# Conditioned grouped convolution followed by a seven-product block matmul with gated LoRA

A Trainium2 kernel in raw Bass, and a series of changes to it. Each change is traced through the code, then its result is given.

The kernel runs a grouped convolution per sample on the PE, adds a per-sample context bias on the DVE, and feeds the result into a block matrix product made of seven phases of 16 products each, with gated LoRA terms. Operands are split into a high and a low part, by ACT and DVE respectively, and each product is three matmuls over these parts. SP carries most loads and stores, Pool loads and stores further weight blocks through `g`, and PSUM holds `acc` for the products and `cps` for convolutions and transposes. Each engine has its own instruction stream, unrolled in Python, and buffers are reused heavily. Only hand-placed semaphores and the order within each stream order the work.

## The inputs

The reference program's inputs, by name, type and shape:

~~~text
x: float32 [32, 128, 2048]
cond_128: float32 [32, 128]
fside_S_0: float32 [128]
L0_cond_weight: float32 [128, 32, 9]
L0_cond_c_weight: float32 [128, 128]
L0_ffn_gate: float32 [8, 16]
L0_ffn_kernel: float32 [2048, 2048]
L0_ffn_bias: float32 [2048]
L0_ffn_lora_A: float32 [16, 32, 2048]
L0_ffn_lora_B: float32 [16, 2048, 32]
L0_ffn_lora_A_shared: float32 [32, 2048]
L0_ffn_lora_B_shared: float32 [2048, 32]
~~~

## The kernel

This version passes the check below. Parts that the changes do not touch are left out, as marked.

~~~python
from contextlib import ExitStack
import concourse.bass as bass
from concourse import mybir
F32 = mybir.dt.float32
F32R = mybir.dt.float32r
ALU = mybir.AluOpType
AX_X = mybir.AxisListType.X
P = 128
NS, CH, L = 32, 128, 2048
GR, TAPS = 4, 9
GC = CH // GR
S4 = 4
WIN = 16
HALF = L // 2
NCH = WIN // 2
XW = P + 2
NB, RANK, NL = 8, 32, 16
R2 = 2 * RANK
R8 = P // NL
RK = RANK // R8
NP = NS // 2
SLOTS = 11
NU = 7 * NP
NV = NS
LORA_PHASES = (1, 4, 5, 6)
AX_PHASES = (0, 1, 3, 4)
EARLY_SPLIT = {5: 0, 8: 1, 11: 2}
STAGE_AT = {2: (0,), 3: (1,), 4: (2, 3), 6: (4,), 9: (5,), 12: (6,)}
FORM_AT = {u: ((u - 2, 0), (u - 2, 1)) for u in range(2, 6)} | {u: ((u // 2 + 1, u % 2),) for u in range(6, 14)}
TAPS_OF = [(2, 1, 1, 0, 12, 0), (5, 0, 2, 0, 4, 12), (3, 2, 1, 0, 12, 4), (1, 0, 1, 4, 12, 0), (4, 3, 1, 0, 8, 8),
           (0, 3, 0, 8, 12, 0)]
GROUPS = (2, 0, 3, 1)
def build(nc, x, cond, conv_bias, conv_w, c_weight, gate, W, ffn_bias, lora_A, lora_B, lora_As, lora_Bs, out):
    def dram(name, shape, dt=F32):
        return nc.dram_tensor(name, shape, dt, kind="Internal").ap()
# ... lines 36 to 48 left out
    with ExitStack() as ctx:
        def sb(name, shape, dt=F32):
            return ctx.enter_context(nc.sbuf_tensor(name, shape, dt))
        def sem(name):
            return ctx.enter_context(nc.semaphore(name))
# ... lines 54 to 81 left out
        G = sb("G", [P, NB, R8])
        acc = ctx.enter_context(nc.psum_tensor("acc", [P, 2, 2, 512], F32))
        cps = ctx.enter_context(nc.psum_tensor("cps", [P, 4, 512], F32))
# ... lines 85 to 87 left out
        T_SRC = [B11, B21, T6_d, T7_d, T4_d, T5_d, B22]
# ... lines 89 to 142 left out
        cw_hi_ready = sem("cw_hi_ready")
        cw_lo_ready = sem("cw_lo_ready")
        edge_zero = sem("edge_zero")
        gexp_ready = sem("gexp_ready")
        rep_ready = sem("rep_ready")
        gcol_done = sem("gcol_done")
        gcol_ready = sem("gcol_ready")
        g_ready = sem("g_ready")
        ctxt_done = sem("ctxt_done")
        ctxt_ready = sem("ctxt_ready")
        ctx_done = sem("ctx_done")
        ctx_ready = sem("ctx_ready")
        ctx_out = sem("ctx_out")
        rows_ready = sem("rows_ready")
        ctx_spread = sem("ctx_spread")
        ctx_copied = sem("ctx_copied")
        y0_hi = sem("y0_hi")
        y0_lo = sem("y0_lo")
        as_done = sem("as_done")
        as_copied = sem("as_copied")
        bs_done = sem("bs_done")
        bs_copied = sem("bs_copied")
        bs_out = sem("bs_out")
        ones_zero = sem("ones_zero")
        ones_ready = sem("ones_ready")
        btwo_zero = sem("btwo_zero")
        bias_in = sem("bias_in")
        bias_hi_ready = sem("bias_hi_ready")
        bias_ready = sem("bias_ready")
        lb_raw_in = sem("lb_raw_in")
        lb_perm = sem("lb_perm")
# ... lines 174 to 243 left out
        def x_split_wait(eng, v):
            if v == 0:
                eng.wait_ge(x0_lo, GR)
            else:
                eng.wait_ge(x_lo_ready, 2 * v)
        def has_conv(u):
            return u < NU and u // NP in (0, 2)
        def conv_index(u):
            return u % NP + (NP if u // NP == 2 else 0)
        def conv_sample(v):
            return 2 * (v % NP) + v // NP
        def y_index(u):
            return u - NP if u // NP == 1 else u - 2 * NP
        def diff_index(u):
            return (NP if u // NP == 6 else 0) + u % NP
        def lora_index(u):
            return LORA_PHASES.index(u // NP) * NP + u % NP
        def ax_index(u):
            return AX_PHASES.index(u // NP) * NP + u % NP
        def final_index(u):
            return (NP if u // NP == 4 else 0) + u % NP
        def part_index(u):
            return (NP if u // NP == 3 else 0) + u % NP
        def b_index(u):
            return lora_index(u) // 2
        def in_lora(u):
            return 0 <= u < NU and u // NP in LORA_PHASES
        def in_ax(u):
            return 0 <= u < NU and u // NP in AX_PHASES
        def early(u):
            return 0 <= u < NU and u // NP in (0, 2, 3)
        block = ctx.enter_context(nc.Block())
        @block.sync
        def _(sp):
            def load_x(v):
                if v == 1:
                    sp.wait_ge(q0_act, GR)
                    sp.wait_ge(q0_dve, GR)
                else:
                    sp.wait_ge(xq_act, v - 1)
                    sp.wait_ge(xq_dve, v - 1)
                if v == NP:
                    sp.wait_ge(bias_ready, 1)
                sp.dma_start(x_raw[:], x[conv_sample(v)]).then_inc(x_in, 16)
            def load_ctx(v):
                if v >= 2:
                    sp.wait_ge(y_evac, 4 * (v - 1))
                n = conv_sample(v)
                sp.dma_start(ctx_bias[:, v % 2, :], ctx_d[n:n + 1, :].to_broadcast([P, CH])).then_inc(cb_in[v % 2], 16)
            def load_lora_A(k):
                if k == 1:
                    sp.wait_ge(as_done, 1)
                elif k >= 2:
                    sp.wait_ge(amix_done, 4)
                sp.dma_start(la_raw[k % 2], lora_A[:, k * R8:(k + 1) * R8, :]).then_inc(la_in[k], 16)
            def load_lora_B(q):
                sp.dma_start(lora_B_raw.rearrange("p (n r) -> p n r", r=RANK),
                             lora_B.rearrange("n (q p) r -> q p n r", p=P)[q]).then_inc(lb_raw_in, 16)
            def load_t(f, c):
                k = NCH * f + c
                if k >= 4:
                    sp.wait_ge(w_lo_ready, k - 3)
                if f == 2 and c == 0:
                    sp.wait_ge(form_out, 64 * NCH)
                sp.dma_start(st[:, k % 4], T_SRC[f][c]).then_inc(t_in[k % 4], 16)
            def load_a(u):
                f, b = u // NP, u % NP // 2
                if ax_index(u) >= 1:
                    sp.wait_ge(a_lo_ready, ax_index(u) // 2)
                if f in (0, 1) and b == 0:
                    sp.wait_ge(amix_out[f], 16 * 2)
                sp.dma_start(a_raw[:], mixed_A[1 if f in (1, 4) else 0][:, b].rearrange("p k n -> p (k n)")
                             ).then_inc(a_in, 16)
# ... lines 317 to 346 left out
            def load_stage(u):
                f, p, b = u // NP, u % NP, u % 2
                sp.wait_ge(stage_out[b], 16 * (u // 2))
                if f == 6:
                    sp.wait_ge(u4_out[p % 2], 16 * (p // 2 + 1))
                src = {1: E1_d, 2: E1_d, 3: U2_d, 4: U3_d, 5: U3_d, 6: U4_d}[f]
                sp.dma_start(stage[b], src[p]).then_inc(stage_in[b], 16)
# ... lines 354 to 383 left out
            def load_bias(half):
                if half == 0:
                    sp.wait_ge(xq_act, NP - 1)
                    sp.wait_ge(xq_dve, NP - 1)
                else:
                    sp.wait_ge(diff_ready, NP)
                row = ffn_bias.rearrange("(a m) -> a m", a=1)[:, half * HALF:(half + 1) * HALF]
                for rows in (R2, R2 + RANK):
                    sp.dma_start(x_raw[rows:rows + 1, 0:HALF], row).then_inc(bias_in, 16)
            def load_a11(u):
                p = u % NP
                if p < 2:
                    sp.wait_ge(yc_out[0], 16 * NP)
                    sp.wait_ge(y_lo_ready, 2 * NP - 1 + p)
                else:
                    sp.wait_ge(s2_ready, p - 1)
                sp.dma_start(a11_buf[p % 2], A11_d[p]).then_inc(a1_in[p % 2], 16)
# ... lines 401 to 409 left out
            def store_mixed_A(i, h):
                sp.wait_ge(aturn_copied, 4 * i + 2 * h + 2)
                sp.dma_start(mixed_A[h][:, :, 2 * i:2 * i + 2, :].rearrange("p b k n -> p b (k n)"),
                             a_stage[h].rearrange("p (b k) n -> p b (k n)", b=NB)).then_inc(amix_out[h], 16)
            def store_part(u):
                sp.wait_ge(ax_ready, ax_index(u) + 1)
                sp.dma_start((part_1 if u // NP == 0 else part_2)[u % NP], ax[:]).then_inc(part_out, 16)
            def store_y(v):
                sp.wait_ge(y_evac, 4 * (v + 1))
                for i, dst in enumerate((A11_d, A12_d) if v < NP else (A21_d, A22_d)):
                    sp.dma_start(dst[v % NP], g[:, i]).then_inc(yc_out[i], 16)
# ... lines 421 to 441 left out
            store_mixed_A(0, 1)
            sp.wait_ge(aturn_done, 4)
            load_lora_B(0)
            load_x(3)
# ... lines 446 to 449 left out
            for u in range(1, NU):
# ... lines 451 to 457 left out
                if f == 2:
                    for i, (ready, buf, dst) in enumerate(((s1_ready, s1_buf, S1_d), (s2_ready, s2_buf, S2_d))):
                        sp.wait_ge(ready, p + 1)
                        sp.dma_start(dst[p], buf).then_inc(s_out[i], 16)
                for w in {3 * NP - 2: (), 3 * NP - 1: (3 * NP, 3 * NP + 1)}.get(u, (u + 2,)):
# ... lines 463 to 499 left out
                if u == NP - 1:
                    sp.wait_ge(y_lo_ready, NP)
                    sp.wait_ge(yc_out[0], 16 * NP)
                    sp.dma_start(Bs_raw.rearrange("p (k r) -> p k r", r=RANK),
# ... lines 504 to 548 left out
                if f + 1 < 7 and p == NP - 1:
                    load_t(f + 1, NCH - 1)
            store_stage(NU - 1)
            for b in range(2):
                sp.wait_ge(stage_out[b], 16 * (NU // 2))
                sp.wait_ge(u4_out[b], 16 * (NP // 2))
        @block.gpsimd
        def _(pool):
            V = nc.gpsimd
            V.memset(ident[:], 0.0).then_inc(id_ready, 1)
            pool.wait_ge(id_ready, 1)
            V.affine_select(out=ident[:], in_=ident[:], compare_op=ALU.not_equal, fill=1.0, base=0,
                            pattern=[[-1, P]], channel_multiplier=1).then_inc(id_ready, 1)
            for j in range(NCH):
                if j == 0:
                    pool.wait_ge(amix_done, 2 * 4)
                    pool.wait_ge(x_in, 16 * 4)
                else:
                    pool.wait_ge(form_out, 64 * j)
                for i, quarter in enumerate((B11, B12, B21, B22)):
                    V.dma_start(g[:, 2 + i], quarter[j]).then_inc(form_in, 16)
                for i, (buf, dst) in enumerate(((5, T7_d), (3, T5_d), (2, T6_d), (4, T4_d))):
                    pool.wait_ge(form_done, 4 * j + i + 1)
                    V.dma_start(dst[j], g[:, buf]).then_inc(form_out, 16)
        @block.scalar
        def _(act):
            A = nc.scalar
            def split_t(f, c):
                k = NCH * f + c
                act.wait_ge(t_in[k % 4], 16 * (k // 4 + 1))
                if f >= 2 and c < 3:
                    act.wait_ge(main_done, NP * (f - 1))
                if f >= 1 and c >= 3:
                    act.wait_ge(w_used, 5 * (f - 1) + c - 2)
                A.copy(w_hi[:, k % SLOTS], st[:, k % 4]).then_inc(w_hi_ready, 1)
            def x_rearrange_one(gr, r):
                return A.copy(x_q[r * GC:(r + 1) * GC, gr, :, 1:1 + P],
                              x_raw[gr * GC:(gr + 1) * GC, r:L:S4].rearrange("p (w j) -> p j w", j=S4))
            def x_rearrange(v):
                act.wait_ge(x_in, 16 * (v + 1))
                x_split_wait(act, v - 1)
                for gr in range(2):
                    for r in range(S4):
                        ins = x_rearrange_one(gr, r)
                ins.then_inc(xq_act, 1)
            def x_split_half(i):
                A.copy(x_hi[:, 2 * i:2 * i + 2], x_q[:, 2 * i:2 * i + 2]).then_inc(x_hi_ready, 1)
            def x_split(v):
                act.wait_ge(xq_act, v)
                act.wait_ge(xq_dve, v)
                act.wait_ge(conv_done, 4 * v)
                for i in range(2):
                    x_split_half(i)
            def y_hi(u):
                f, b = u // NP, u % 2
                if u >= 2:
                    act.wait_ge(main_done, u - 1)
                    if in_ax(u - 2):
                        act.wait_ge(ax_done, ax_index(u - 2) + 1)
                if f == 0:
                    act.wait_ge(y_evac, 4 * (u + 1))
                    src = g[:, 0]
                elif f == 2:
                    act.wait_ge(s2_ready, u % NP + 1)
                    src = s2_buf
                elif f in (3, 6):
                    act.wait_ge(diff_ready, diff_index(u) + 1)
                    src = y_in_buf[b]
                else:
                    act.wait_ge(y_in[b], 16 * (y_index(u) // 2 + 1))
                    src = y_in_buf[b]
                A.copy(y_buf[b][:, :, 0, :], src.rearrange("p (k o) -> p k o", o=P)).then_inc(y_hi_ready, 1)
            def a_split(u):
                f, p = u // NP, u % NP
                a = ax_index(u)
                if a >= 1:
                    act.wait_ge(ax_done, a)
                if p == 0:
                    if f == 0:
                        act.wait_ge(as_copied, 1)
                    A.copy(a_parts[:, :, RANK:R2], as_sb[:, 1 if f in (1, 4) else 0]).then_inc(as_hi_ready, 1)
                act.wait_ge(a_in, 16 * (a // 2 + 1))
                A.copy(a_parts[:, :, 0:RANK].rearrange("p c (k r) -> p c k r", k=RK), a_in_order).then_inc(a_hi_ready, 1)
            def b_split(u):
                n = lora_index(u)
                act.wait_ge(b_in, 32 * (n // 2 + 1))
                act.wait_ge(bsh_in, {1: 32, 4: 64, 5: 96, 6: 96}[u // NP])
                if n >= 1:
                    act.wait_ge(lora_done, n)
                A.copy(b_hi[:], b_raw[:]).then_inc(b_hi_ready, 1)
            def bias_hi(half):
                act.wait_ge(bias_in, 32 * (half + 1))
                if half == 0:
                    act.wait_ge(btwo_zero, 1)
                else:
                    act.wait_ge(lora_done, 2 * NP)
                A.copy(b_two[R2:R2 + 1, :], x_raw[R2:R2 + 1, 0:HALF])
                A.copy(b_two[R2 + RANK:R2 + RANK + 1, :], x_raw[R2 + RANK:R2 + RANK + 1, 0:HALF]).then_inc(bias_hi_ready, 1)
            def rearrange_0(i, rows):
                gr = GROUPS[i]
                for r in rows:
                    ins = A.copy(x_q[r * GC:(r + 1) * GC, gr, :, 1:1 + P],
                                 x_raw[gr * GC:(gr + 1) * GC, r:L:S4].rearrange("p (w j) -> p j w", j=S4))
                return ins
            def split_0(i):
                act.wait_ge(q0_act, i + 1)
                act.wait_ge(q0_dve, i + 1)
                A.copy(x_hi[:, GROUPS[i]], x_q[:, GROUPS[i]]).then_inc(x0_hi, 1)
            def perm_lora_B(q):
                act.wait_ge(lb_raw_in, 16 * (q + 1))
                if q == 0:
                    act.wait_ge(ctx_out, 16)
                else:
                    act.wait_ge(bmix_out, 16 * q)
                A.copy(lora_B_perm.rearrange("p k (n r) -> p k n r", r=R8),
                       lora_B_raw.rearrange("p (n k r) -> p k n r", k=RK, r=R8)).then_inc(lb_perm, 1)
            def copy_turn(q):
                act.wait_ge(bt_done, q + 1)
                A.copy(b_turn, cps[:, 0, :]).then_inc(bt_ready, 1)
            def copy_mixed_A(n):
                act.wait_ge(amix_done, n + 1)
                if n == 0:
                    act.wait_ge(ctxt_done, 1)
                elif n == 1:
                    act.wait_ge(ctx_out, 16)
                elif n < 4:
                    act.wait_ge(aturn_done, n - 1)
                elif n == 4:
                    act.wait_ge(w_lo_ready, NCH)
                A.copy(mixed[n].rearrange("p (t w) -> p t w", t=4),
                       acc[:, 1, n % 2, :].rearrange("p (w t) -> p t w", t=4)).then_inc(amix_copied, 1)
            def copy_ax(a):
                act.wait_ge(ax_done, a + 1)
                if a >= 1:
                    act.wait_ge(ax_ready, a)
                else:
                    act.wait_ge(ones_ready, 2)
                A.copy(ax_tmp[0:R2, :], ax_ps[R2:P, :])
                A.copy(ax_tmp[R2:P, :], ax_ps[0:R2, :]).then_inc(ax_upper, 1)
            act.dma_start(b_raw[:, 0:GC * TAPS], conv_w.rearrange("o i k -> o (i k)")).then_inc(conv_w_in, 16)
            act.dma_start(x_raw[:], x[0]).then_inc(x_in, 16)
            for c in range(4):
                act.dma_start(st[:, c], B11[c]).then_inc(t_in[c], 16)
            for d in range(3):
                act.wait_ge(cwt_done, d + 1)
                A.copy(cw_hi[:, :, 2 - d].rearrange("p g (s o) -> p s g o", s=S4),
                       cps[:, d, :].rearrange("p (s g o) -> p s g o", s=S4, g=GR)).then_inc(cw_hi_ready, 1)
            act.wait_ge(x_in, 16)
            act.wait_ge(edge_zero, 2)
            rearrange_0(0, (3,)).then_inc(q0_act, 1)
            rearrange_0(1, (2,))
            split_0(0)
            rearrange_0(1, (3,)).then_inc(q0_act, 1)
            split_0(1)
            rearrange_0(2, (3,)).then_inc(q0_act, 1)
            split_0(2)
            rearrange_0(3, (2, 3)).then_inc(q0_act, 1)
            split_0(3)
            for c in range(4):
                split_t(0, c)
            act.wait_ge(y_evac, 4)
            for h, ready in enumerate((y0_hi, y_hi_ready)):
                A.copy(y_buf[0][:, 4 * h:4 * h + 4, 0, :], g[:, 0, h * 512:(h + 1) * 512].rearrange("p (k o) -> p k o", o=P)
                       ).then_inc(ready, 1)
            act.wait_ge(x_in, 16 * 2)
            x_split_wait(act, 0)
            x_rearrange_one(0, 0)
            x_rearrange_one(0, 1)
            split_t(0, 4)
            x_rearrange_one(0, 2)
            split_t(0, 5)
            x_rearrange_one(0, 3)
            x_rearrange_one(1, 0)
            split_t(0, 6)
            x_rearrange_one(1, 1)
            split_t(0, 7)
            x_rearrange_one(1, 2)
            copy_mixed_A(0)
            x_rearrange_one(1, 3).then_inc(xq_act, 1)
            copy_mixed_A(1)
            act.wait_ge(xq_act, 1)
            act.wait_ge(xq_dve, 1)
            act.wait_ge(conv_done, 4)
            x_split_half(0)
            copy_mixed_A(2)
            x_split_half(1)
            copy_mixed_A(3)
            x_rearrange(2)
            copy_mixed_A(4)
            act.wait_ge(xq_act, 2)
            act.wait_ge(xq_dve, 2)
            act.wait_ge(conv_done, 4 * 2)
            x_split_half(0)
            copy_mixed_A(5)
            x_split_half(1)
            copy_mixed_A(6)
            y_hi(1)
            copy_mixed_A(7)
            perm_lora_B(0)
            copy_turn(0)
            for u in range(1, NU):
                f, p = u // NP, u % NP
                pu, pf = u - 1, (u - 1) // NP
                if pf == 0:
                    act.wait_ge(main_done, u)
                    if pu >= 2:
                        act.wait_ge(stage_out[pu % 2], 16 * (pu // 2))
                    else:
                        act.wait_ge(amix_out[pu % 2], 16 * 2)
                    A.copy(stage[pu % 2], acc_flat[pu % 2]).then_inc(evac_act, 1)
                if in_lora(pu) and pu % 2 == 0:
                    b_split(pu)
                if f in AX_PHASES and p % 2 == 0:
                    a_split(u)
# ... lines 763 to 782 left out
                if u == NP - 1:
                    act.wait_ge(bs_done, 1)
                    A.copy(Bs_out, cps[:, 3, :]).then_inc(bs_copied, 1)
                if u in (NP - 1, 5 * NP):
                    bias_hi(0 if u == NP - 1 else 1)
                if f in (1, 4):
# ... lines 789 to 796 left out
                    A.copy(ax_hl[:, u % 2, 0, :], ax[:])
                    A.copy(ax_hl[0:R2, u % 2, 1, :], ax[0:R2, :]).then_inc(ax_hi_ready, 1)
                if f == 4:
                    act.wait_ge(axd_ready, p + 1)
                    if p >= 1:
                        act.wait_ge(axd_out, 16 * p)
                    A.copy(axd_hl[:, 0, :], ax_diff[:])
                    A.copy(axd_hl[0:R2, 1, :], ax_diff[0:R2, :]).then_inc(axd_hi_ready, 1)
                if f + 1 < 7 and p in EARLY_SPLIT:
                    split_t(f + 1, EARLY_SPLIT[p])
# ... lines 807 to 810 left out
        def _(dve):
            V = nc.vector
            def split_t(f, c):
                k = NCH * f + c
                dve.wait_ge(w_hi_ready, k + 1)
                V.tensor_tensor(w_lo[:, k % SLOTS], st[:, k % 4], w_hi[:, k % SLOTS].bitcast(F32), ALU.subtract
                                ).then_inc(w_lo_ready, 1)
            def x_rearrange(v):
                dve.wait_ge(x_in, 16 * (v + 1))
                x_split_wait(dve, v - 1)
                for gr in range(2, GR):
                    for r in range(S4):
                        ins = V.tensor_copy(x_q[r * GC:(r + 1) * GC, gr, :, 1:1 + P],
                                            x_raw[gr * GC:(gr + 1) * GC, r:L:S4].rearrange("p (w j) -> p j w", j=S4))
                ins.then_inc(xq_dve, 1)
            def x_split_half(v, i):
                dve.wait_ge(x_hi_ready, 2 * (v - 1) + i + 1)
                V.tensor_tensor(x_lo[:, 2 * i:2 * i + 2], x_q[:, 2 * i:2 * i + 2],
                                x_hi[:, 2 * i:2 * i + 2].bitcast(F32), ALU.subtract).then_inc(x_lo_ready, 1)
            def x_split(v):
                for i in range(2):
                    x_split_half(v, i)
            def y_group(v, i):
                gr = GROUPS[i]
                dve.wait_ge(conv_done, 4 * v + i + 1)
                V.tensor_tensor(y_conv[:, :, gr * GC:(gr + 1) * GC], cps[:, gr, :].rearrange("p (t o) -> p t o", o=GC),
                                ctx_bias[:, v % 2, gr * GC:(gr + 1) * GC].unsqueeze(1).to_broadcast([P, WIN, GC]),
                                ALU.add).then_inc(y_evac, 1)
            def y_evacuate(v):
                if v >= 2:
                    dve.wait_ge(cb_in[v % 2], 16 * (v // 2))
                if v >= 1:
# ... lines 843 to 846 left out
                    if v <= NP:
                        dve.wait_ge(y_lo_ready, v)
                    else:
                        dve.wait_ge(s1_ready, v - NP)
                for i in range(GR):
                    y_group(v, i)
            def sums(u):
                p = u % NP
                dve.wait_ge(y_evac, 4 * (NP + p + 1))
                if p >= 1:
                    dve.wait_ge(s_out[0], 16 * p)
# ... lines 858 to 862 left out
                if p >= 1:
                    dve.wait_ge(s_out[1], 16 * p)
                    dve.wait_ge(y_lo_ready, u)
                else:
                    dve.wait_ge(b_lo_ready, NP // 2)
                V.tensor_tensor(s2_buf, s1_buf, a11_buf[p % 2], ALU.subtract).then_inc(s2_ready, 1)
            def difference(u):
                b = u % 2
                dve.wait_ge(y_in[b], 16 * (y_index(u) // 2 + 1))
                dve.wait_ge(other_in[b], 16 * (diff_index(u) // 2 + 1))
                V.tensor_tensor(y_in_buf[b], y_in_buf[b], other[b], ALU.subtract).then_inc(diff_ready, 1)
# ... lines 874 to 883 left out
            def y_lo(u):
                f, b = u // NP, u % 2
                src = g[:, 0] if f == 0 else s2_buf if f == 2 else y_in_buf[b]
                dve.wait_ge(y_hi_ready, u + 1)
                V.tensor_tensor(y_buf[b][:, :, 1, :], src.rearrange("p (k o) -> p k o", o=P),
                                y_buf[b][:, :, 0, :].bitcast(F32), ALU.subtract).then_inc(y_lo_ready, 1)
            def a_split(u):
                f, p = u // NP, u % NP
# ... lines 892 to 899 left out
            def b_split(u):
                dve.wait_ge(b_hi_ready, b_index(u) + 1)
                V.tensor_tensor(b_two[0:R2, :], b_raw[0:R2, :], b_hi[0:R2, :].bitcast(F32), ALU.subtract
                                ).then_inc(b_lo_ready, 1)
            def bias_lo(half):
                dve.wait_ge(bias_hi_ready, half + 1)
                row = slice(R2 + RANK, R2 + RANK + 1)
                V.tensor_tensor(b_two[row, :], x_raw[row, 0:HALF], b_two[row, :].bitcast(F32), ALU.subtract
                                ).then_inc(bias_ready, 1)
            def pre_add(u):
                b, n = u % 2, lora_index(u)
                dve.wait_ge(stage_in[b], 16 * ((u - NP) // 2 + 1))
                dve.wait_ge(xres_in[b], 16 * (n // 2 + 1))
                V.tensor_tensor(stage[b], stage[b], xres[b], ALU.add).then_inc(pre_added, 1)
# ... lines 914 to 949 left out
            V.memset(wpad, 0.0).then_inc(wpad_zero, 1)
            V.memset(x_q[:, :, :, 0:1], 0.0).then_inc(edge_zero, 1)
            V.memset(x_q[:, :, :, XW - 1:XW], 0.0).then_inc(edge_zero, 1)
            for buf in (ax_prev, ax_diff):
                V.memset(buf[:], 0.0).then_inc(gpair_zero, 1)
# ... lines 955 to 968 left out
            def rearrange_0(i, rows):
                gr = GROUPS[i]
                for r in rows:
                    ins = V.tensor_copy(x_q[r * GC:(r + 1) * GC, gr, :, 1:1 + P],
                                        x_raw[gr * GC:(gr + 1) * GC, r:L:S4].rearrange("p (w j) -> p j w", j=S4))
                ins.then_inc(q0_dve, 1)
            def split_0(i):
                gr = GROUPS[i]
                dve.wait_ge(x0_hi, i + 1)
                V.tensor_tensor(x_lo[:, gr], x_q[:, gr], x_hi[:, gr].bitcast(F32), ALU.subtract).then_inc(x0_lo, 1)
            def copy_turned_A(n):
                i, j = divmod(n, 4)
                h, c0 = j // 2, j % 2 * 4
                dve.wait_ge(aturn_done, n + 1)
                if i == 1 and j % 2 == 0:
                    dve.wait_ge(amix_out[h], 16)
                V.tensor_copy(a_stage[h][:, :, c0 * R8:(c0 + 4) * R8].rearrange("p q (c r) -> p q c r", c=4),
                              cps[:, GROUPS[j], :].rearrange("p (c q r) -> p q c r", c=4, r=R8)).then_inc(aturn_copied, 1)
            def copy_mixed_B(q):
                dve.wait_ge(bmix_done, q + 1)
                V.tensor_copy(b_stage, cps[0:NB * R8, 1, :]).then_inc(bmix_copied, 1)
            dve.wait_ge(x_in, 16)
            rearrange_0(0, (0, 1, 2))
            rearrange_0(1, (0, 1))
            split_0(0)
            dve.wait_ge(ctxt_done, 1)
            V.tensor_copy(cwT, acc[:, 0, 0, 0:CH]).then_inc(ctxt_ready, 1)
            V.tensor_copy(condT, acc[:, 0, 0, CH:CH + NS]).then_inc(ctxt_ready, 1)
            V.tensor_copy(gate_exp.rearrange("b (n r) -> b n r", r=R8),
                          gate_sb[:].unsqueeze(2).to_broadcast([NB, NL, R8])).then_inc(gexp_ready, 1)
            split_0(1)
            rearrange_0(2, (0, 1, 2))
            dve.wait_ge(ctx_done, 1)
            V.tensor_tensor(ctx_sum, acc[0:NS, 1, 0, 0:CH], bias_bc, ALU.add).then_inc(ctx_ready, 1)
            rearrange_0(3, (0, 1))
            split_0(2)
            dve.wait_ge(ctx_spread, 1)
            V.tensor_copy(ctx_bias[:].rearrange("p v o -> p (v o)"), acc[:, 0, 0, 256:512]).then_inc(ctx_copied, 1)
            dve.wait_ge(gcol_done, 1)
            V.tensor_copy(gate_col[:], acc[:, 0, 1, 0:NB]).then_inc(gcol_ready, 1)
            dve.wait_ge(ctx_copied, 1)
            y_group(0, 0)
            split_0(3)
            y_group(0, 1)
            split_t(0, 0)
            y_group(0, 2)
            y_group(0, 3)
            split_t(0, 1)
            for h, (ready, done) in enumerate(((y0_hi, y0_lo), (y_hi_ready, y_lo_ready))):
                dve.wait_ge(ready, 1)
                V.tensor_tensor(y_buf[0][:, 4 * h:4 * h + 4, 1, :],
                                g[:, 0, h * 512:(h + 1) * 512].rearrange("p (k o) -> p k o", o=P),
                                y_buf[0][:, 4 * h:4 * h + 4, 0, :].bitcast(F32), ALU.subtract).then_inc(done, 1)
            for c in range(2, 7):
                split_t(0, c)
            dve.wait_ge(gcol_ready, 1)
            dve.wait_ge(rep_ready, 1)
            dve.wait_ge(gpair_zero, 2)
            for i, dst in enumerate((G[:], gate_pair[0][:, :, 0, :], gate_pair[1][:, :, 1, :])):
                V.tensor_tensor(dst, gate_col[:].unsqueeze(2).to_broadcast([P, NB, R8]),
                                rep[:].unsqueeze(1).to_broadcast([P, NB, R8]), ALU.mult).then_inc(g_ready, 1)
            split_t(0, 7)
            dve.wait_ge(as_done, 1)
            V.tensor_copy(as_sb[:].rearrange("p h k r -> p (h k r)"), acc[:, 1, 1, :]).then_inc(as_copied, 1)
            x_rearrange(1)
            copy_turned_A(0)
            x_split_half(1, 0)
            copy_turned_A(1)
            x_split_half(1, 1)
            copy_turned_A(2)
            copy_turned_A(3)
# ... lines 1040 to 1125 left out
        def _(pe):
            T = nc.tensor
            def conv(v):
                for i, gr in enumerate(GROUPS):
                    if v == 0:
                        pe.wait_ge(x0_lo, i + 1)
                        if i == 0:
                            pe.wait_ge(cw_lo_ready, 3)
                    elif i == 0:
                        pe.wait_ge(x_lo_ready, 2 * v)
                        pe.wait_ge(y_evac, 4 * v)
                        if v == NP:
                            pe.wait_ge(bs_copied, 1)
                    if v < NP:
                        if v in (1, 2):
                            pe.wait_ge(aturn_copied, 4 * (v - 1) + i + 1)
                        if i == 1 and v >= 2:
                            pe.wait_ge(bt_ready, v - 1)
                        if i == 0 and v >= 3:
                            pe.wait_ge(ax_ready, v - 1)
                        if i == 3 and v >= 2:
                            pe.wait_ge(bmix_copied, v - 1)
                    elif v in (NP, NP + 1) and i == 0:
                        pe.wait_ge(ax_ready, NP + v - 1)
                    n = 0
                    for _, row, col, k0, k1, t0 in TAPS_OF:
                        for xs, ws in ((x_hi, 0), (x_hi, 1), (x_lo, 0)):
                            ins = T.matmul(cps[:, gr, t0 * GC:(t0 + k1 - k0) * GC], xs[:, gr, row, col:col + P],
                                           cw_strip[ws][:, gr, k0 * GC:k1 * GC], start=(n == 0), stop=(n == 17))
                            n += 1
                    ins.then_inc(conv_done, 1)
                    if v == 0 and i == 0:
                        pe.wait_ge(ctxt_ready, 2)
                        T.matmul(acc[0:NS, 1, 0, 0:CH], condT, cwT, start=True, stop=True).then_inc(ctx_done, 1)
                        pe.wait_ge(gexp_ready, 1)
                        T.matmul(acc[:, 0, 1, 0:NB], gate_exp, ident[0:NB, 0:NB], start=True, stop=True
                                 ).then_inc(gcol_done, 1)
                    if v == 0 and i == 1:
                        pe.wait_ge(rows_ready, 2)
                        pe.wait_ge(ctx_ready, 1)
                        for j in range(2):
                            ins = T.matmul(acc[:, 0, 0, 256 + j * CH:256 + (j + 1) * CH], one_row[j], ctx_sum,
                                           start=True, stop=True)
                        ins.then_inc(ctx_spread, 1)
# ... lines 1170 to 1183 left out
            def ax_part(u):
# ... lines 1185 to 1188 left out
                if u < NP:
                    pe.wait_ge(y_evac, min(4 * max(u + 1, 2) + 1, 4 * NP))
                elif u == 2 * NP - 1:
                    pe.wait_ge(y_evac, 4 * NP + 1)
                for c in range(NCH):
                    ins = T.matmul(ax_ps, a_parts[:, c, :], y_buf[b][:, c].rearrange("p h r -> p (h r)"),
                                   start=(c == 0), stop=(c == NCH - 1))
                ins.then_inc(ax_done, 1)
            def turn_lora_B(q):
                pe.wait_ge(lb_perm, q + 1)
                if q == 0:
                    pe.wait_ge(aturn_copied, 6)
                pe.wait_ge(y_evac, min(4 * max(q + 2, 2), 4 * NP))
                for k4 in range(RK):
                    ins = T.transpose(cps[:, 0, k4 * P:(k4 + 1) * P], lora_B_perm[:, k4, :], ident[:])
                ins.then_inc(bt_done, 1)
            def mix_B(q):
                pe.wait_ge(bt_ready, q + 1)
                if q == 0:
                    pe.wait_ge(aturn_copied, 8)
                T.matmul(cps[0:NB * R8, 1, :], G[:].rearrange("p b r -> p (b r)"), b_turn, start=True, stop=True
                         ).then_inc(bmix_done, 1)
            def mix_A(n):
                i, j = divmod(n, 4)
                if n == 0:
                    pe.wait_ge(g_ready, 3)
                    pe.wait_ge(ctx_ready, 1)
                if n >= 2:
                    pe.wait_ge(amix_copied, n - 1)
                if n == 1:
                    pe.wait_ge(as_copied, 1)
                for k in range(2):
                    pe.wait_ge(la_in[2 * i + k], 16)
                    ins = T.matmul(acc[:, 1, n % 2, :], (ax_prev, ax_diff)[k][:],
                                   la_raw[k].rearrange("p (w t) -> p w t", t=WIN)[:, :, 4 * j:4 * j + 4],
                                   start=(k == 0), stop=(k == 1))
                ins.then_inc(amix_done, 1)
            def turn_A(n):
                i, j = divmod(n, 4)
                pe.wait_ge(amix_copied, n + 1)
                pe.wait_ge(y_evac, n + 1)
                for t in range(4):
                    ins = T.transpose(cps[:, GROUPS[j], t * P:(t + 1) * P], mixed[n][:, t * P:(t + 1) * P], ident[:])
                ins.then_inc(aturn_done, 1)
            def turn_shared_A():
                pe.wait_ge(as_raw_in, 16)
                for t in range(WIN):
                    ins = T.transpose(acc[:, 1, 1, t * RANK:(t + 1) * RANK], As_raw[:, t:L:WIN], ident[0:RANK, 0:RANK])
                ins.then_inc(as_done, 1)
            def keep_warm(n):
                for _ in range(n):
                    T.matmul(acc[:, 1, 0, :], zeros[:, 0:P], zeros, start=True, stop=True)
            def product(u):
                f, p, b = u // NP, u % NP, u % 2
                if u == 0:
                    pe.wait_ge(y0_lo, 1)
                else:
                    pe.wait_ge(y_lo_ready, u + 1)
                if u == 1:
                    pe.wait_ge(amix_copied, 2 * 4)
                if u >= 2:
                    if u - 2 < NP:
                        pe.wait_ge(evac_act, u - 1)
                    else:
                        pe.wait_ge(evac_dve, u - 1 - NP)
                for c in range(NCH):
                    k = NCH * f + c
                    if u == 0 and c == 4:
                        pe.wait_ge(y_lo_ready, 1)
                    if p == 0:
                        pe.wait_ge(w_lo_ready, k + 1)
                    for part, wt in ((0, w_hi), (0, w_lo), (1, w_hi)):
                        for m in range(2):
                            ins = T.matmul(acc[:, b, m, :], y_buf[b][:, c, part, :],
                                           wt[:, k % SLOTS, m * 512:(m + 1) * 512],
                                           start=(c == 0 and part == 0 and wt is w_hi),
                                           stop=(c == NCH - 1 and part == 1 and f not in LORA_PHASES))
                    if c == NCH - 1:
                        ins.then_inc(main_done, 1)
                    elif p == NP - 1 and c < 5 and f + 1 < 7:
                        ins.then_inc(w_used, 1)
                    if c == 2 and in_lora(u - 1):
                        lora(u - 1)
                    if u == 1 and c == 2:
                        ax_part(0)
                    if f in AX_PHASES and (u == 1 and c == 5 or u >= 2 and c == 3):
                        ax_part(u)
                    if c == 4 and 1 <= u < NP:
                        turn_lora_B(u)
                    if c == 5 and u == NP - 1:
                        pe.wait_ge(bs_raw_in, 16)
                        for k4 in range(4):
                            ins = T.transpose(cps[:, 3, k4 * P:(k4 + 1) * P], Bs_raw[:, k4 * P:(k4 + 1) * P], ident[:])
                        ins.then_inc(bs_done, 1)
            pe.wait_ge(zeros_ready, 1)
            keep_warm(2)
            pe.wait_ge(id_ready, 2)
            pe.wait_ge(wpad_ready, 1)
            wp = wpad.rearrange("p k i -> p (k i)")
            for d in range(3):
                for s in range(S4):
                    k0 = (4 * d + 3 - s) * GC
                    ins = T.transpose(cps[:, d, s * P:(s + 1) * P], wp[:, k0:k0 + P], ident[:])
                ins.then_inc(cwt_done, 1)
            keep_warm(3)
            pe.wait_ge(small_in, 16 * 4)
            T.transpose(acc[:, 0, 0, 0:CH], cw_raw, ident[:])
            T.transpose(acc[:, 0, 0, CH:CH + NS], cond_raw, ident[0:NS, 0:NS]).then_inc(ctxt_done, 1)
            keep_warm(2)
            conv(0)
            turn_shared_A()
            keep_warm(1)
            pe.wait_ge(gcol_ready, 1)
            product(0)
            mix_A(0)
            for n in range(1, 4):
                mix_A(n)
                turn_A(n - 1)
            turn_A(3)
            conv(1)
            mix_A(4)
            for n in range(5, 8):
                mix_A(n)
                turn_A(n - 1)
            turn_A(7)
            turn_lora_B(0)
            mix_B(0)
            for u in range(1, NU):
                if has_conv(u + 1):
                    conv(conv_index(u + 1))
                product(u)
                if u < NP:
                    mix_B(u)
            lora(NU - 1)
INPUTS = ["x", "cond_128", "fside_S_0", "L0_cond_weight", "L0_cond_c_weight", "L0_ffn_gate", "L0_ffn_kernel",
          "L0_ffn_bias", "L0_ffn_lora_A", "L0_ffn_lora_B", "L0_ffn_lora_A_shared", "L0_ffn_lora_B_shared"]
def kernel(**inputs):
# ... lines 1326 to 1330 left out
    for name in INPUTS:
        a = np.ascontiguousarray(inputs[name])
        arrays[f"in_{name}"] = a
        aps.append(nc.dram_tensor(f"in_{name}", a.shape, mybir.dt.from_np(a.dtype), kind="ExternalInput").ap())
    out = nc.dram_tensor("out", (NS, CH, L), F32, kind="ExternalOutput").ap()
# ... lines 1336 to 1339 left out
~~~

## The check

Each version is built for the chip and then run in the instruction-level simulator with its race detector on. The run must end, and the outputs must be finite and agree with the reference within bounds. A version can fail by a data race (a PSUM bank conflict among them), a semaphore race, a deadlock, NaN or inf, wrong values, a read of memory that it has not written, or a refusal by the build. The simulator fills memory that was never written with NaN and refuses most reads of bytes that still belong to an earlier tile.

## Change 1, to the kernel above

~~~diff
--- before.py
+++ after.py
@@ -155,7 +155,6 @@
         ctx_out = sem("ctx_out")
         rows_ready = sem("rows_ready")
         ctx_spread = sem("ctx_spread")
-        ctx_copied = sem("ctx_copied")
         y0_hi = sem("y0_hi")
         y0_lo = sem("y0_lo")
         as_done = sem("as_done")
@@ -1003,10 +1002,7 @@
             rearrange_0(3, (0, 1))
             split_0(2)
             dve.wait_ge(ctx_spread, 1)
-            V.tensor_copy(ctx_bias[:].rearrange("p v o -> p (v o)"), acc[:, 0, 0, 256:512]).then_inc(ctx_copied, 1)
-            dve.wait_ge(gcol_done, 1)
-            V.tensor_copy(gate_col[:], acc[:, 0, 1, 0:NB]).then_inc(gcol_ready, 1)
-            dve.wait_ge(ctx_copied, 1)
+            V.tensor_copy(ctx_bias[:].rearrange("p v o -> p (v o)"), acc[:, 0, 0, 256:512])
             y_group(0, 0)
             split_0(3)
             y_group(0, 1)
@@ -1021,6 +1017,8 @@
                                 y_buf[0][:, 4 * h:4 * h + 4, 0, :].bitcast(F32), ALU.subtract).then_inc(done, 1)
             for c in range(2, 7):
                 split_t(0, c)
+            dve.wait_ge(gcol_done, 1)
+            V.tensor_copy(gate_col[:], acc[:, 0, 1, 0:NB]).then_inc(gcol_ready, 1)
             dve.wait_ge(gcol_ready, 1)
             dve.wait_ge(rep_ready, 1)
             dve.wait_ge(gpair_zero, 2)
@@ -1298,7 +1296,6 @@
             conv(0)
             turn_shared_A()
             keep_warm(1)
-            pe.wait_ge(gcol_ready, 1)
             product(0)
             mix_A(0)
             for n in range(1, 4):
~~~

The change removes the semaphore `ctx_copied`, moves the DVE copy into `gate_col` below the `split_t(0, c)` loop, and removes the PE wait on `gcol_ready` before `product(0)`. Two things are to be checked: whether `y_group(0, 0)` reads `ctx_bias` only after the copy into it has completed, and whether `gate_col` is copied out of `acc[:, 0, 1, 0:NB]` before `product(0)` writes there.

DVE's `V.tensor_copy(ctx_bias[:]...` now carries no increment, and the next DVE instruction is the add of `y_group(0, 0)`. With `GROUPS[0]` equal to 2, that add reads columns 64 to 95 of `ctx_bias[:, 0]`, which the copy has just written. Its one wait is `conv_done` at 1, raised by PE at i = 0 of `conv(0)`; PE raises `ctx_spread`, on which the copy waits, only at i = 1. So `conv_done` says nothing about the copy. The Trainium skill's page "VectorE: DVE Perf Modes" states that the DRAIN between two DVE instructions does not make a same-engine read-after-write safe. The read of `ctx_bias` races with the write.

`gate_col` is now copied after `split_t(0, 2)` to `split_t(0, 6)`, while `y0_lo` is raised before them. `product(0)` starts at `y0_lo` 1 and `w_lo_ready` 1, and its first matmuls write `acc[:, 0, 1, :]`, so they can overwrite the gate values unread. This second fault is met later, since DVE passes `y_group(0, 0)` before it can raise `y0_lo`.

Verdict: it fails with a data race.

Result: the version failed with a data race.

~~~text
RaceCondition: Single-core race (core 0)
READ(ctx_bias) without proper synchronization with prior op WRITE(ctx_bias) which is DVE instruction #31, but this READ is only synchronized with DVE instructions through #27.
Prior Instruction I-4207 : DVE TensorCopy wait:S[ctx_spread]>=1 out=[dt.float32@ctx_bias_set:[[256, 128], [1, 256]]] in=[dt.float32@acc_set+256:[[2048, 128], [1, 256]]] 
Current Instruction I-4209 : DVE TensorTensor wait:S[conv_done]>=1 out=[dt.float32@g_set+64:[[8192, 128], [128, 16], [1, 32]]] in=[dt.float32@cps_set+1024:[[2048, 128], [1, 512]], dt.float32@ctx_bias_set+64:[[256, 128], [0, 16], [1, 32]]] op=AluOpType.add  update:S[y_evac]++1
~~~

## Change 2, to the kernel above

~~~diff
--- before.py
+++ after.py
@@ -1298,7 +1298,6 @@
             conv(0)
             turn_shared_A()
             keep_warm(1)
-            pe.wait_ge(gcol_ready, 1)
             product(0)
             mix_A(0)
             for n in range(1, 4):
~~~

The change removes the PE wait on `gcol_ready` that stood between `keep_warm(1)` and `product(0)`. Two things are to be checked: whether the `y0_lo` wait in `product(0)` orders its writes to `acc[:, 0, 1, :]` after the DVE copy into `gate_col`, and whether the copy into `ctx_bias` has finished reading `acc[:, 0, 0, 256:512]` before `product(0)` writes that bank.

`product(0)` writes both banks `acc[:, 0, 0, :]` and `acc[:, 0, 1, :]`, and with u = 0 it first executes `pe.wait_ge(y0_lo, 1)`. In DVE's stream the copy into `gate_col` stands before `y_group(0, 0)`. The subtraction that raises `y0_lo` stands after all four groups and waits for `y0_hi`, which ACT raises only once `y_evac` is 4. The Trainium skill's page "PSUM — Partial Sum Buffer" states that VectorE's queue is strict FIFO and that an increment attached to an engine instruction fires on its completion. By the time `y0_lo` is 1, the read of `acc[:, 0, 1, 0:NB]` is over.

The copy out of `acc[:, 0, 0, 256:512]` raises `ctx_copied`, and DVE waits for that before `y_group(0, 0)`, so it too precedes `y0_lo`. The earlier reads of this bank, into `cwT` and `condT`, are closed by `pe.wait_ge(ctxt_ready, 2)` inside `conv(0)`.

`gcol_ready` still guards the DVE products that read `gate_col`, and `mix_A(0)` waits for their three `g_ready` increments.

Verdict: it passes the check.

Result: the version passed the check.

## Change 3, to the kernel above

~~~diff
--- before.py
+++ after.py
@@ -598,7 +598,7 @@
                 act.wait_ge(xq_dve, v)
                 act.wait_ge(conv_done, 4 * v)
                 for i in range(2):
-                    x_split_half(i)
+                    A.copy(x_hi[:, 2 * i:2 * i + 2], x_q[:, 2 * i:2 * i + 2]).then_inc(x_hi_ready, 1)
             def y_hi(u):
                 f, b = u // NP, u % 2
                 if u >= 2:
@@ -706,18 +706,19 @@
             split_0(3)
             for c in range(4):
                 split_t(0, c)
-            act.wait_ge(y_evac, 4)
-            for h, ready in enumerate((y0_hi, y_hi_ready)):
-                A.copy(y_buf[0][:, 4 * h:4 * h + 4, 0, :], g[:, 0, h * 512:(h + 1) * 512].rearrange("p (k o) -> p k o", o=P)
-                       ).then_inc(ready, 1)
+            copy_mixed_A(0)
+            copy_mixed_A(1)
+            y_hi(0)
             act.wait_ge(x_in, 16 * 2)
             x_split_wait(act, 0)
             x_rearrange_one(0, 0)
+            copy_mixed_A(2)
             x_rearrange_one(0, 1)
+            copy_mixed_A(3)
+            x_rearrange_one(0, 2)
             split_t(0, 4)
-            x_rearrange_one(0, 2)
+            x_rearrange_one(0, 3)
             split_t(0, 5)
-            x_rearrange_one(0, 3)
             x_rearrange_one(1, 0)
             split_t(0, 6)
             x_rearrange_one(1, 1)
~~~

In the ACT stream, calls to `copy_mixed_A(0)` through `copy_mixed_A(3)` are added earlier, `y_hi(0)` replaces the two half copies into `y_buf[0]`, and `x_split` has its helper inlined. Two things are to be checked: whether `amix_done` can reach 1 before ACT issues `y_hi(0)`, and whether `y0_hi` receives the increment on which the DVE waits before it increments `y0_lo`.

ACT's stream now runs `split_t(0, 0)` to `split_t(0, 3)` and then `copy_mixed_A(0)`, which waits for `amix_done` at 1. That increment comes from `mix_A(0)`, which PE issues after `product(0)`. `product(0)` with u = 0 begins with `pe.wait_ge(y0_lo, 1)`, and `y0_lo` depends on the high part of `y_buf[0]`, which ACT would write only in `y_hi(0)`, behind `copy_mixed_A(1)`. ACT therefore stands before the work that would let `amix_done` rise.

`y0_hi` was raised by the first half of the deleted loop. `y_hi(0)` makes one whole copy and raises only `y_hi_ready`, so `y0_hi` has no increment left. DVE finishes its four groups and `split_t(0, 1)`, then waits for `y0_hi` at 1 before the subtraction that raises `y0_lo`.

DVE waits on `y0_hi`, PE on `y0_lo`, ACT on `amix_done`: a deadlock. The calls of `copy_mixed_A(0)` to `copy_mixed_A(3)` further down also remain, which would raise `amix_copied` twice for each, but ACT never reaches them. The inlined line in `x_split` equals its helper.

Verdict: it deadlocks.

Result: the version deadlocked.

~~~text
DeadlockException: Deadlock detected!
simulate(): machine quiescent with 12 timeline(s) still parked — deadlock:
  Core 0: DVE is stuck at I-4237 (TensorTensor, kernel.py:1020): y0_hi (Sem136) is 0 and must be >= 1. Nothing found on this core adds to it.
  Core 0: SP is stuck at I-68 (DMACopy, kernel.py:308): w_lo_ready (Sem164) is 2 and must be >= 3. DVE I-4241 (TensorTensor, kernel.py:817) would add 1, but comes 2 instructions after I-4237, where DVE is stuck; 53 more instructions would add to it.
  Core 0: PL is stuck at I-2157 (EventSemaphore, just before kernel.py:569): amix_done (Sem110) is 0 and must be >= 8. PE I-7273 (Matmult, kernel.py:1223) would add 1, but comes 52 instructions after I-7211, where PE is stuck; 7 more instructions would add to it.
[cut]
~~~
